# A change to a kernel

A Trainium2 kernel in raw Bass. Each change is traced through the code before it is run; then its result is given, and at the end why.

## The inputs

From the reference program:

~~~python
kernel_name = 'mk_seq_preln_d4_jaxref_r8_a78c78'
~~~

The reference program's inputs, by name, type and shape:

~~~text
L0_attn_x: float32 [16, 256, 128]
L0_attn_Wq: float32 [128, 1024]
L0_attn_Wk: float32 [128, 1024]
L0_attn_Wv: float32 [128, 1024]
L0_attn_Wg: float32 [128, 1024]
L0_attn_Wo: float32 [1024, 128]
L0_attn_w1: float32 [128, 342]
L0_attn_w2: float32 [128, 342]
L0_attn_w3: float32 [342, 128]
L0_attn_g_attn: float32 [128]
L0_attn_g_ffn: float32 [128]
L0_ffn_weight: float32 [128, 128]
L0_ffn_bias: float32 [128]
L1_attn_Wq: float32 [128, 128]
L1_attn_bq: float32 [128]
L1_attn_Wk: float32 [128, 128]
L1_attn_bk: float32 [128]
L1_attn_Wv: float32 [128, 128]
L1_attn_bv: float32 [128]
L1_attn_Wo: float32 [128, 128]
L1_attn_bo: float32 [128]
L1_ffn_wg: float32 [128, 8]
L1_ffn_w1: float32 [8, 128, 512]
L1_ffn_b1: float32 [8, 512]
L1_ffn_w2: float32 [8, 512, 128]
L1_ffn_b2: float32 [8, 128]
L2_attn_Wq: float32 [128, 128]
L2_attn_Wk: float32 [128, 128]
L2_attn_Wv: float32 [128, 128]
L2_attn_Wo: float32 [128, 128]
L2_ffn_ln1_g: float32 [128]
L2_ffn_ln1_b: float32 [128]
L2_ffn_w1: float32 [512, 128]
L2_ffn_b1: float32 [512]
L2_ffn_ln2_g: float32 [512]
L2_ffn_ln2_b: float32 [512]
L2_ffn_w2: float32 [128, 512]
L2_ffn_b2: float32 [128]
L3_attn_ln_gamma: float32 [128]
L3_attn_ln_beta: float32 [128]
L3_attn_W_in: float32 [128, 512]
L3_attn_b_in: float32 [512]
L3_attn_conv_w: float32 [4, 256]
L3_attn_conv_b: float32 [256]
L3_attn_W_x: float32 [256, 96]
L3_attn_W_dt: float32 [64, 256]
L3_attn_b_dt: float32 [256]
L3_attn_A_log: float32 [256, 16]
L3_attn_D: float32 [256]
L3_attn_W_out: float32 [256, 128]
L3_attn_b_out: float32 [128]
L3_ffn_router_w: float32 [128, 8]
L3_ffn_router_b: float32 [8]
L3_ffn_w1: float32 [8, 128, 512]
L3_ffn_b1: float32 [8, 512]
L3_ffn_w2: float32 [8, 512, 128]
L3_ffn_b2: float32 [8, 128]
L3_ffn_ln_g: float32 [128]
L3_ffn_ln_b: float32 [128]
~~~

## The kernel

This version passes the check below. Parts that the changes do not touch are left out, as marked.

~~~python
from contextlib import ExitStack
import concourse.bass as bass
import numpy as np
from concourse import mybir
F32 = mybir.dt.float32
BF16 = mybir.dt.bfloat16
I32 = mybir.dt.int32
U32 = mybir.dt.uint32
ALU = mybir.AluOpType
ACT = mybir.ActivationFunctionType
AXX = mybir.AxisListType.X
ds = bass.ds
P = 128
SEQ = 256
NSEQ = 16
NTILE = NSEQ * SEQ // P
# ... lines 17 to 21 left out
def wait_apart(eng, g, sem, value):
# ... lines 23 to 25 left out
    if eng is g.pool:
        eng.tensor_tensor(scrap, g.ones[:, 0:1], g.ones[:, 0:1], ALU.mult)
# ... lines 28 to 52 left out
def constants():
    c = {}
    t = np.arange(P)
# ... lines 56 to 58 left out
    same = (t // blk) == (u // blk)
    mid = np.where(same & (loc_t >= half) & (loc_u >= half) & (u <= t), 1.0, 0.0)
    mid -= np.where(same & (loc_t < half) & (loc_u < half) & (u > t), 1.0, 0.0)
    upto = np.where(u <= t, 1.0, 0.0)
    def from_to(a, b):
        return np.where((t.T >= a) & (t.T < b), 1.0, 0.0).reshape(P, 1)
    both = [from_to(half, blk), from_to(blk, blk + half)]
    first = both + [from_to(half, P), from_to(blk + half, P)]
    second = both + [from_to(0, half), from_to(0, blk + half)]
    c["gate_sums"] = np.stack([np.concatenate([mid] + ends, 1) for ends in (first, second)], 1)
# ... lines 69 to 74 stand in the diff
    spare = np.zeros((E_N * CAP1, ROW), np.int32)
    spare[:, P] = RESULTS + np.arange(E_N * CAP1)
    c["spare_rows"] = spare.view(np.float32)
    c["expert_order"] = np.broadcast_to(8.0 - np.arange(8), (P, 8))
    freq = np.exp(np.arange(0, 8, 2, dtype=np.float32) * np.float32(-np.log(10000.0) / 8))
    ang = (np.arange(SEQ, dtype=np.float32)[:, None] * freq).T
    rope = np.zeros((HD, RH, SEQ), np.float32)
    rope[0::2], rope[1::2] = np.cos(ang)[:, None, :], -np.sin(ang)[:, None, :]
    c["rope"] = rope.reshape(P, SEQ)
    c["max_rows"] = np.where((u % 64 < 24) & (u % 8 == np.arange(8)), 1.0, 0.0)
    r = u - DR
    c["part_sum"] = np.where((r >= 0) & (r < 3 * NS) & (r % NS == np.arange(NS)), 1.0, 0.0)
    c["part_signs"] = np.concatenate([np.where((r >= n * NS) & (r < 3 * NS), -1.0, 0.0) for n in (1, 2)], 1)
    own = np.where(t <= u, 0.0, -3e38)
    c["causal"] = np.concatenate([own, np.zeros((P, P)), own], 1)
    return {k: np.ascontiguousarray(v if v.dtype == np.int32 else v.astype(np.float32)) for k, v in c.items()}
# ... lines 91 to 94 left out
def load(nc, g):
    g.loaded = nc.alloc_semaphore("loaded")
    sig = Signals(nc, "load")
    sb = Space(nc, "load")
# ... lines 99 to 102 left out
    with nc.Block() as block:
# ... lines 104 to 108 left out
        def _(pool):
            pool.memset(g.ident[:, :], 0.0).then_inc(made, 1)
            pool.memset(g.neg_half[:, :], -0.5)
            pool.memset(g.ones[:, :], 1.0)
            pool.memset(g.zeros[:, :], 0.0)
            pool.wait_ge(made, 1)
            pool.affine_select(out=g.ident[:, :], in_=g.ident[:, :], compare_op=ALU.not_equal, fill=1.0,
# ... lines 116 to 126 left out
class Norm:
    def __init__(self, g, sb, sig, eps2=None):
# ... lines 129 to 134 left out
    def vector(self, dve):
# ... lines 136 to 139 left out
        if self.eps2 is None:
# ... lines 141 to 149 left out
    def gpsimd(self, pool):
# ... lines 151 to 153 left out
        if self.eps2 is not None:
# ... lines 155 to 162 left out
    def __init__(self, g, sb, sig, n=2):
# ... lines 164 to 179 left out
def gla(nc, g):
    sb, sig = Space(nc, "gla"), Signals(nc, "gla")
# ... lines 182 to 234 left out
        before = ORDER[i]
# ... lines 236 to 242 left out
    def pe_item(pe, s, k, item):
# ... lines 244 to 250 left out
        if kind == "h":
            pe.wait_ge(hn_ready, s + 1)
            for t in range(2):
                ins = pe.transpose(PB[:, t * P:(t + 1) * P], hn[:, t, :], g.ident[:, :])
# ... lines 255 to 279 left out
    def act_item(act, s, k, item):
# ... lines 281 to 290 left out
        if kind == "k" or kind == "q":
            psum, done, summed = (k_psum, ksq_ready, kss_ready) if kind == "k" else (q_psum, qsq_ready, qss_ready)
# ... lines 293 to 297 left out
            act.activation(sq[:, :], PB[:, :], ACT.Square).then_inc(done, 1)
# ... lines 299 to 304 left out
    def dve_item(dve, s, k, item):
# ... lines 306 to 315 left out
        if kind == "k" or kind == "q":
            done, summed = (ksq_ready, kss_ready) if kind == "k" else (qsq_ready, qss_ready)
            dve.wait_ge(done, s * 4 + (c + 1))
            dve.tensor_reduce(ss[:, int(kind == "k"), c // 2, (c % 2) * 8:(c % 2 + 1) * 8],
                              sq[:, :].rearrange("p (h d) -> p h d", d=DK), AXX, ALU.add).then_inc(summed, 1)
        if kind == "v":
# ... lines 322 to 324 left out
            dve.tensor_tensor(chunk_out(vs[k], c).rearrange("p (h d) -> p h d", d=DK),
                              PB[:, :].rearrange("p (h d) -> p h d", d=DK),
                              rnk[:, c // 2, (c % 2) * 8:(c % 2 + 1) * 8].unsqueeze(2).broadcast_to([P, 8, DK]),
# ... lines 328 to 404 left out
    def dve_factors(dve, s, hp):
# ... lines 406 to 409 left out
        def factor(t, col, n):
            return e[:, t, P + col:P + col + n].unsqueeze(2).broadcast_to([P, n, 64])
        def of_tiles(col):
            return e[:, :, P + col:P + col + 1].broadcast_to([P, 2, 64])
# ... lines 414 to 422 left out
    def dve_seen(dve, s, hp):
        b = hp % 2
        wait_apart(dve, g, s_psum, at(s, hp))
        for hd in range(2):
            dve.copy_predicated(sT[b][:, hd, 0:2 * P], g.seen[:, :], SC[hd][:, 0:2 * P]).then_inc(sc_ready, 1)
# ... lines 428 to 432 left out
    def turns(eng, start, body, end):
        for step in range(HP):
            start(eng, step)
        body(eng, 0, 0, 1)
        with eng.Fori(0, NSEQ // 2 - 1) as i:
# ... lines 438 to 475 left out
    with nc.Block() as block:
# ... lines 477 to 482 left out
        def _(dve):
# ... lines 484 to 486 left out
            dve.tensor_copy(identb[:, :], g.ident[:, :])
            dve.tensor_tensor(heads[:, :], g.ident[:, 0:16], g.ident[:, 16:32], ALU.add).then_inc(headed, 1)
            dve.wait_ge(headed, 1)
            dve.tensor_tensor(heads[:, :], heads[:, :], g.ident[:, 32:48], ALU.add).then_inc(headed, 1)
            dve.wait_ge(headed, 2)
            dve.tensor_copy(sel[:, :, :], heads[:, :].unsqueeze(2).broadcast_to([P, HEADS, DK]))
            for b in R:
                for t in (sT[b],):
                    flat = t[tuple([slice(None)] * len(t.shape))]
                    ins = dve.memset(flat, 0.0)
# ... lines 497 to 504 left out
        def _(pool):
# ... lines 506 to 512 left out
            def scales(s):
                for j, out, summed, bounded, done in ((1, rnk[:, :, :], kss_ready, kmax_ready, rnk_ready),
# ... lines 515 to 518 left out
                    pool.tensor_tensor(out, ss[:, j, :, :], halves(g.neg_half[:, 0:2 * HEADS]), ALU.pow)\
                        .then_inc(done, 1)
# ... lines 521 to 531 left out
            nothing = halves(g.zeros[:, 0:2 * HEADS])
            with pool.Fori(0, NSEQ // 2) as i:
# ... lines 534 to 551 left out
def swiglu(nc, g):
    sb, sig = Space(nc, "ffn"), Signals(nc, "ffn")
# ... lines 554 to 574 left out
    with nc.Block() as block:
# ... lines 576 to 581 left out
        def _(dve):
# ... lines 583 to 633 left out
            with dve.Fori(0, NSEQ // 2 - 1) as i:
# ... lines 635 to 640 left out
        def _(pool):
            with pool.Fori(0, NSEQ // 2) as i:
# ... lines 643 to 647 left out
        def _(act):
# ... lines 649 to 666 left out
            with act.Fori(0, NSEQ // 2 - 1) as i:
# ... lines 668 to 670 left out
        def _(pe):
            pe.wait_ge(prep, 2)
            def tokens(i):
                for u in U:
# ... lines 675 to 677 left out
                    for h in range(2):
                        ins = pe.transpose(T[u][:, h * P:(h + 1) * P], hn[u][:, h, :], g.ident[:, :])
# ... lines 680 to 702 left out
            with pe.Fori(1, NSEQ // 2 - 1) as i:
# ... lines 704 to 713 left out
    def step(self, f, apart=None):
        for u in self.items:
            if self.n:
                if apart:
                    wait_apart(self.eng, apart, self.sems[u], self.i * self.per + self.n)
                else:
                    self.eng.wait_ge(self.sems[u], self.i * self.per + self.n)
            f(u).then_inc(self.sems[u], 1)
        self.n += 1
# ... lines 723 to 726 left out
        ins = dve.tensor_scalar(out[:, h, :], g.x[:, ds(s * (2 * P) + h * P, P)], mean_of(g, s * 2 + h),
                                scale_of(scale, s * 2 + h), ALU.subtract, ALU.mult)
    return ins
MX_STEPS = 12
def mx_quantise(chain, x, y, amax, sc, z, r, t, n):
# ... lines 732 to 735 left out
    def wide(ap):
        return ap.unsqueeze(2).broadcast_to([P, n, 32])
    chain.step(lambda u: dve.tensor_reduce(amax[u][:, :], blocks(x[u]), AXX, ALU.max, apply_absolute_value=True))
    chain.step(lambda u: dve.tensor_scalar(sc[u][:, :], amax[u][:, :], float(np.float32(1 / 7.5)) / 8, 1e-30 / 8,
# ... lines 740 to 754 left out
    def ties(u):
        for k in range(3):
            ins = dve.tensor_scalar(t[u][:, k, 0:w], z[u][:, k, 0:w], 0.5 * 2 ** k, float(2 ** k), ALU.is_ge, ALU.mult)
# ... lines 758 to 764 left out
def mx_linear(nc, g):
    sb, sig = Space(nc, "mx"), Signals(nc, "mx")
# ... lines 767 to 783 left out
    with nc.Block() as block:
        @block.vector
        def _(dve):
# ... lines 787 to 793 left out
            flat = [xn[u][:, :, :].rearrange("p a b -> p (a b)") for u in U]
            def quantised(i):
# ... lines 796 to 800 left out
                mx_quantise(ch, flat, y, amax, sc, z, r, t, 8)()
# ... lines 802 to 811 left out
            with dve.Fori(0, NSEQ // 2 - 1) as i:
# ... lines 813 to 819 left out
        def _(act):
            with act.Fori(0, NSEQ // 2) as i:
# ... lines 822 to 825 left out
        def _(pe):
            pe.wait_ge(wq_steps, MX_STEPS + 2)
            pe.transpose(T[0][:, 0:P], g.mx_w[:, :], g.ident[:, :]).then_inc(wT_psum, 1)
            pe.wait_ge(wT_ready, 1)
            def product(i):
                for u in U:
                    pe.wait_ge(steps[u], i * (MX_STEPS + 3) + MX_STEPS + 3)
                    for h in range(2):
                        ins = pe.transpose(T[u][:, h * P:(h + 1) * P], xn[u][:, h, :], g.ident[:, :])
                    ins.then_inc(xT_psum[u], 1)
                for u in U:
# ... lines 837 to 839 left out
                    for h in range(2):
                        o = O[u][:, h * P:(h + 1) * P]
                        pe.matmul(o, xT[u][:, h * P:(h + 1) * P], wT[:, :], start=True, stop=False)
                        ins = pe.matmul(o, g.ones[0:1, :], g.mx_b[:, :], start=False, stop=True)
                    ins.then_inc(o_psum[u], 1)
            product(0)
            with pe.Fori(1, NSEQ // 2) as i:
# ... lines 847 to 849 left out
def causal_attention(nc, g):
    sb, sig = Space(nc, "ca"), Signals(nc, "ca")
# ... lines 852 to 854 left out
    QS = float(P) ** -0.5
# ... lines 856 to 874 left out
    with nc.Block() as block:
        @block.vector
        def _(dve):
# ... lines 878 to 884 left out
            def attended(i, more=True):
# ... lines 886 to 892 left out
                for u in U:
                    dve.wait_ge(sm_ready[u], i + 1)
                    dve.tensor_reduce(mx[u][:, 0:1], sm[u][:, 0:P], AXX, ALU.max)
                    dve.tensor_reduce(mx[u][:, 1:2], sm[u][:, P:3 * P], AXX, ALU.max).then_inc(mx_ready[u], 1)
# ... lines 897 to 923 left out
            with dve.Fori(0, NSEQ // 2 - 1) as i:
# ... lines 925 to 930 left out
        def _(act):
# ... lines 932 to 936 left out
            def attended(i, more=True):
# ... lines 938 to 942 left out
                for u in U:
                    act.wait_ge(nmx_ready[u], i + 1)
                    act.activation(sm[u][:, 0:P], sm[u][:, 0:P], ACT.Exp, bias=mx[u][:, 0:1],
                                   accum_out=sums[u][:, 0:1])
                    act.activation(sm[u][:, P:3 * P], sm[u][:, P:3 * P], ACT.Exp, bias=mx[u][:, 1:2],
                                   accum_out=sums[u][:, 1:2]).then_inc(p_ready[u], 1)
# ... lines 949 to 954 left out
            with act.Fori(0, NSEQ // 2 - 1) as i:
# ... lines 956 to 958 left out
        def _(pe):
            def tokens(i):
                for u in U:
                    pe.wait_ge(xn_ready[u], i + 1)
                    for h in range(2):
                        ins = pe.transpose(B[u][3][:, h * P:(h + 1) * P], xn[u][:, h, :], g.ident[:, :])
                    ins.then_inc(xT_psum[u], 1)
            def attended(i, more=True):
                for u in U:
# ... lines 968 to 973 left out
                    for h in range(2):
                        o = B[u][2][:, h * P:(h + 1) * P]
                        pe.matmul(o, xT[u][:, h * P:(h + 1) * P], g.l1_Wv[:, :], start=True, stop=False)
                        ins = pe.matmul(o, g.ones[0:1, :], g.l1_bv[:, :], start=False, stop=True)
# ... lines 978 to 983 left out
                for u in U:
                    pe.wait_ge(p_ready[u], i + 1)
                    for j in range(3):
                        ins = pe.transpose(B[u][0][:, j * P:(j + 1) * P], sm[u][:, j * P:(j + 1) * P], g.ident[:, :])
# ... lines 988 to 1005 left out
            with pe.Fori(1, NSEQ // 2 - 1) as i:
                attended(i)
            attended(NSEQ // 2 - 1, False)
    sb.close()
    sig.close()
E_N, HID = 8, 512
HC = HID // P
GT = 4
NGROUP = NTILE // GT
TOKENS = NTILE * P
CAP1 = 2 * ((TOKENS + E_N - 1) // E_N)
# ... lines 1017 to 1022 stand in the diff
    norm = Norm(g, sb, sig)
    xn = [sb(f"xn{u}", [P, 2, P]) for u in U]
    xT = [sb(f"xT{u}", [P, SEQ]) for u in U]
    rows = [g.xT[:, :], sb("rows", [P, NTILE * ROW])[:, :]]
    lg = sb("lg", [P, NTILE * E_N])
    xn_ready, xT_psum, xT_ready, kept0, kept1, lg_psum, lg_ready = (
        sig("xn", 2), sig("xTp", 2), sig("xT", 2), sig("kept0", 2), sig("kept1", 2), sig("lgp", 2), sig("lg", 2))
    T = [g.pb[2 * u] for u in U]
    L = [g.pb[2 * u + 1] for u in U]
    a3 = [sb(f"a{k}", [P, NTILE, E_N]) for k in range(8)]
    b2 = [sb(f"b{k}", [P, NTILE]) for k in range(6)]
    total = sb("total", [P, 3, NTILE * E_N])
    done, exp_ready, oh_ready, cum_psum, cum_ready = sig("done"), sig("exp"), sig("oh"), sig("cump"), sig("cum")
# ... lines 1036 to 1051 stand in the diff
        return ap[:, :].unsqueeze(2).broadcast_to([P, NTILE, E_N])
    def per_expert(ap):
        return ap.unsqueeze(1).broadcast_to([P, NTILE, E_N])
    def row_ids(k):
        return rows[k].rearrange("p (t c) -> p t c", c=ROW)[:, :, P].bitcast(I32)
    with nc.Block() as block:
        @block.vector
        def _(dve):
            norm.vector(dve)
            for k in range(2):
                dve.tensor_copy(row_ids(k), g.ids[:, k, :])
            def logits(i):
# ... lines 1064 to 1068 left out
                for u in U:
                    dve.wait_ge(lg_psum[u], i + 1)
                    dve.tensor_copy(lg[:, ds(i * (4 * E_N) + u * 2 * E_N, 2 * E_N)], L[u][:, 0:2 * E_N])\
                        .then_inc(lg_ready[u], 1)
            logits(0)
            with dve.Fori(1, NSEQ // 2) as i:
                logits(i)
            n = [0]
            def step(ins):
                n[0] += 1
                ins.then_inc(done, 1)
                dve.wait_ge(done, n[0])
            for u in U:
                dve.wait_ge(lg_ready[u], NSEQ // 2)
            lg3 = lg[:, :].rearrange("p (t e) -> p t e", e=E_N)
            pr, oh1, oh2, tmp, val, hit, over, even = a3
            m, s1, p1, p2, w1, w2 = b2
            step(dve.tensor_reduce(m[:, :], lg3, AXX, ALU.max))
            step(dve.tensor_tensor(pr[:, :, :], lg3, per_tile(m), ALU.subtract))
            dve.tensor_scalar(base[:, :], g.expert_order[:, :], -float(cap), 8.0 * cap - 1.0, ALU.mult, ALU.add)
            dve.tensor_scalar(spare[:, :, :], g.ids[:, :, :], float(E_N * cap), None, ALU.add)
            dve.wait_ge(exp_ready, 1)
            step(dve.tensor_reduce(s1[:, :], pr[:, :, :], AXX, ALU.add))
            step(dve.reciprocal(s1[:, :], s1[:, :]))
            step(dve.tensor_tensor(pr[:, :, :], pr[:, :, :], per_tile(s1), ALU.mult))
            for oh, top in ((oh1, p1), (oh2, p2)):
                step(dve.tensor_reduce(top[:, :], pr[:, :, :], AXX, ALU.max))
                step(dve.tensor_tensor(tmp[:, :, :], pr[:, :, :], per_tile(top), ALU.is_equal))
                step(dve.tensor_tensor(tmp[:, :, :], tmp[:, :, :], per_expert(g.expert_order[:, :]), ALU.mult))
                step(dve.tensor_reduce(m[:, :], tmp[:, :, :], AXX, ALU.max))
                step(dve.tensor_tensor(oh[:, :, :], tmp[:, :, :], per_tile(m), ALU.is_equal))
                if oh is oh1:
                    step(dve.scalar_tensor_tensor(out=pr[:, :, :], in0=oh[:, :, :], scalar=-2.0, in1=pr[:, :, :],
                                                  op0=ALU.mult, op1=ALU.add))
            step(dve.tensor_tensor(m[:, :], p1[:, :], p2[:, :], ALU.add))
            step(dve.reciprocal(m[:, :], m[:, :]))
            step(dve.tensor_tensor(w1[:, :], p1[:, :], m[:, :], ALU.mult))
            step(dve.tensor_tensor(w2[:, :], p2[:, :], m[:, :], ALU.mult))
# ... lines 1107 to 1140 stand in the diff
            else:
                dve.tensor_copy(hit[:, :, :], oh1[:, :, :]).then_inc(oh_ready, 1)
            def queued(k, oh, wk, chosen, place):
                step(dve.tensor_tensor(chosen, chosen, oh[:, :, :], ALU.mult))
                step(dve.tensor_tensor(place, place, per_expert(base[:, :]), ALU.add))
                step(dve.tensor_tensor(place, place, chosen, ALU.mult))
                step(dve.tensor_reduce(ok[:, :], chosen, AXX, ALU.add))
                step(dve.tensor_reduce(m[:, :], place, AXX, ALU.add))
                step(dve.tensor_tensor(g.gate[:, k, :], wk[:, :], ok[:, :], ALU.mult))
                step(dve.tensor_scalar(ok[:, :], ok[:, :], -1.0, 1.0, ALU.mult, ALU.add))
# ... lines 1151 to 1153 left out
            for k in range(2):
                dve.wait_ge(cum_psum, k + 1)
                step(dve.tensor_copy(total[:, 0, :], tot_bank[:, 0:256]))
                step(dve.tensor_copy(total[:, 2, :], cum_bank[:, 0:256]))
                tv = total[:, :, :].rearrange("p k (t e) -> p k t e", e=E_N)
                for e in range(E_N):
                    ins = dve.tensor_tensor_scan(tv[:, 1, :, e], tv[:, 0, :, e], g.zeros[:, 0:NTILE], 0.0,
                                                 ALU.add, ALU.add)
                step(ins)
                step(dve.tensor_copy(small[1 + k][:, :], tv[:, 1, NTILE - 1, :]))
                step(dve.tensor_tensor(total[:, 1, :], total[:, 1, :], total[:, 0, :], ALU.subtract))
                place = total[:, 2, :].rearrange("p (t e) -> p t e", e=E_N)
                step(dve.tensor_tensor(total[:, 2, :], total[:, 2, :], total[:, 1, :], ALU.add))
                if k:
                    step(dve.tensor_tensor(place, place, per_expert(small[1][:, :]), ALU.add))
                if not by_weight:
                    step(dve.tensor_scalar(tmp[:, :, :], place, cap + 0.5, None, ALU.is_le))
                    queued(k, (oh1, oh2)[k], (w1, w2)[k], tmp[:, :, :], place)
                elif k == 0:
                    step(dve.tensor_tensor(place2[:, :], total[:, 2, :], flat(over), ALU.mult))
                else:
                    step(dve.tensor_scalar(tmp[:, :, :], place, cap + 0.5, None, ALU.is_le))
                    step(dve.tensor_tensor(tmp[:, :, :], tmp[:, :, :], even[:, :, :], ALU.mult))
                    step(dve.tensor_tensor(place, place, tmp[:, :, :], ALU.mult))
                    step(dve.tensor_tensor(place2[:, :], place2[:, :], total[:, 2, :], ALU.add))
                    step(dve.tensor_tensor(over[:, :, :], over[:, :, :], tmp[:, :, :], ALU.add))
                    for j in range(2):
                        step(dve.tensor_copy(tmp[:, :, :], over[:, :, :]))
                        step(dve.tensor_copy(total[:, 2, :], place2[:, :]))
                        queued(j, (oh1, oh2)[j], (w1, w2)[j], tmp[:, :, :], place)
                dve.tensor_copy(small[3][:, :], small[1][:, :]).then_inc(cum_ready, 1)
        @block.gpsimd
        def _(pool):
            norm.gpsimd(pool)
            with pool.Fori(0, NSEQ // 2) as i:
# ... lines 1189 to 1204 left out
        def _(act):
            with act.Fori(0, NSEQ // 2) as i:
# ... lines 1207 to 1215 left out
            act.wait_ge(done, 2)
            act.activation(flat(a3[0]), flat(a3[0]), ACT.Exp).then_inc(exp_ready, 1)
        @block.tensor
        def _(pe):
            with pe.Fori(0, NSEQ // 2) as i:
                for u in U:
                    pe.wait_ge(xn_ready[u], i + 1)
                    for h in range(2):
                        ins = pe.transpose(T[u][:, h * P:(h + 1) * P], xn[u][:, h, :], g.ident[:, :])
                    ins.then_inc(xT_psum[u], 1)
                for u in U:
                    pe.wait_ge(xT_ready[u], i + 1)
                    for h in range(2):
                        o = L[u][:, h * E_N:(h + 1) * E_N]
                        ins = pe.matmul(o, xT[u][:, h * P:(h + 1) * P], w[:, :], start=True, stop=bias is None)
                        if bias is not None:
# ... lines 1232 to 1241 stand in the diff
                    pe.wait_ge(cum_ready, 1)
                oh = flat((a3[6], a3[7])[k] if by_weight else (a3[1], a3[2])[k])
                pe.matmul(cum_bank[:, 0:256], g.upto[:, :], oh, start=True, stop=True)
                pe.matmul(tot_bank[:, 0:256], g.ones[:, :], oh, start=True, stop=True).then_inc(cum_psum, 1)
    sb.close()
    sig.close()
def experts(nc, g, name, w1, b1, w2, b2, last, cap, queue, results):
    sb, sig = Space(nc, name), Signals(nc, name)
    TILES = cap // P
    HT = TILES // 2
    W = HT * P
    N = 2 * E_N
# ... lines 1254 to 1270 left out
    with nc.Block() as block:
        @block.sync
        def _(sp):
            for e in range(E_N):
# ... lines 1275 to 1291 left out
        def _(pool):
# ... lines 1293 to 1302 left out
            with pool.Fori(0, NGROUP) as i:
# ... lines 1304 to 1315 left out
        def _(pe):
            def turned(u):
# ... lines 1318 to 1321 left out
                for t in range(HT):
                    ins = pe.transpose(T[u % 2][:, t * P:(t + 1) * P], x[e % XR][:, half * HT + t, 0:P], g.ident[:, :])
# ... lines 1324 to 1341 left out
            turned(0)
            for u in range(N + 1):
                if u + 1 < N:
                    turned(u + 1)
# ... lines 1346 to 1350 left out
        def _(dve):
            def turned(u):
# ... lines 1353 to 1356 left out
            def result(u):
# ... lines 1358 to 1360 left out
                dve.tensor_tensor(y[u % YR][:, :, :], Y[u % 2][:, 0:W].rearrange("p (t d) -> p t d", d=P),
                                  b2[:, u // 2, :].unsqueeze(1).broadcast_to([P, HT, P]), ALU.add).then_inc(y_ready, 1)
            turned(0)
            for u in range(N + 1):
                if u + 1 < N:
                    turned(u + 1)
                if u:
                    result(u - 1)
            flat = acc[:, :, :].rearrange("p t d -> p (t d)")
            for i in range(NGROUP):
# ... lines 1371 to 1400 left out
                if last:
# ... lines 1402 to 1408 left out
                    dve.tensor_tensor(acc[:, :, :], acc[:, :, :],
                                      g.l3_ln_g[:, :].unsqueeze(1).broadcast_to([P, GT, P]), ALU.mult)\
                        .then_inc(ln_ready, 1)
                    dve.wait_ge(ln_ready, i * 4 + 2)
                    dve.tensor_tensor(acc[:, :, :], acc[:, :, :],
                                      g.l3_ln_b[:, :].unsqueeze(1).broadcast_to([P, GT, P]), ALU.add)\
                        .then_inc(ln_ready, 1)
                    dve.wait_ge(ln_ready, i * 4 + 3)
                    dve.tensor_tensor(g.x[:, cols], flat, g.x[:, cols], ALU.add).then_inc(ln_ready, 1)
# ... lines 1418 to 1424 left out
def router3(nc, g):
    router(nc, g, "r3", g.r3_w, g.r3_b, True, CAP3, g.queue3)
def experts3(nc, g):
    experts(nc, g, "e3", g.e3_w1, g.e3_b1, g.e3_w2, g.e3_b2, True, CAP3, g.queue3, g.results3)
# ... lines 1429 to 1438 left out
        step = places[1] - places[0] if len(places) > 1 else 1
# ... lines 1440 to 1445 left out
def rope_attention(nc, g):
    sb, sig = Space(nc, "ra"), Signals(nc, "ra")
    norm = Norm(g, sb, sig)
    fin = Finish(g, sb, sig, 1)
    SC = float(HD) ** -0.5
# ... lines 1451 to 1481 left out
    def pe_tokens(pe, n):
# ... lines 1483 to 1485 left out
        for h in range(2):
            ins = pe.transpose(PR[0][:, h * P:(h + 1) * P], xn[:, h, :], g.ident[:, :])
# ... lines 1488 to 1515 left out
    def pe_scores(pe, s, k, p, a):
# ... lines 1517 to 1521 left out
        for t in range(2):
            out = SB[a][:, t * 256:(t + 1) * 256]
            pe.matmul(out, kk[k][rows, p, t * P:(t + 1) * P], qz[k][rows, p, :], start=True, stop=False)
            ins = pe.matmul(out, max_of[every, p:p + 1].broadcast_to([64, P]), neg[k][every, :],
# ... lines 1526 to 1537 left out
    def pe_heads(pe, s):
        pe.wait_ge(cs0_ready, s + 1)
        pe.wait_ge(cs1_ready, s + 1)
        for t in range(2):
            for a in range(4):
                ins = pe.transpose(PR[t][:, a * P:(a + 1) * P], cs[:, a, t * P:(t + 1) * P], g.ident[:, :])
        ins.then_inc(ct_psum, 1)
    def pe_normalised(pe, s):
        pe.wait_ge(cn_ready, s + 1)
        for t in range(2):
            ins = pe.transpose(PR[0][:, t * P:(t + 1) * P], cn[:, t, :], g.ident[:, :])
# ... lines 1549 to 1567 left out
        for step in range(RP):
# ... lines 1569 to 1606 left out
    def dve_rotate(dve, n):
# ... lines 1608 to 1610 left out
        dve.tensor_tensor(halves(qk[:, :]), halves(PR[1][:, :]),
                          g.rope[:, :].unsqueeze(1).broadcast_to([P, 2, SEQ]), ALU.mult).then_inc(rope_ready, 1)
    def dve_maxima(dve, n, p):
        for a in range(2):
            dve.wait_ge(m_psum, n * RH + (2 * p + a + 1))
            dve.tensor_reduce(mx[:, :, a, p], halves(MX[a]), AXX, ALU.max).then_inc(mx_ready, 1)
# ... lines 1617 to 1629 left out
    def dve_divided(dve, s):
# ... lines 1631 to 1636 left out
        for t in range(2):
            ins = dve.tensor_tensor(cn[:, t, :].rearrange("p (h d) -> p h d", h=RH), views[t][:, :, 0:HD],
                                    rinv[:, t, :].unsqueeze(2).broadcast_to([P, RH, HD]), ALU.mult)
# ... lines 1640 to 1655 left out
        for step in range(RP):
# ... lines 1657 to 1704 left out
        for step in range(RP):
# ... lines 1706 to 1722 left out
    def turns(eng, start, body, end):
        start(eng)
        body(eng, 0, 0, True, True)
        with eng.Fori(0, (NSEQ - 4) // 3) as i:
# ... lines 1727 to 1731 left out
    with nc.Block() as block:
        @block.sync
        def _(sp):
            def spread(n, k):
                D = g.rope_rows[k]
                ready = (hi_ready, mid_ready, low_ready)
                for part, side, (at, many, step) in WRITES:
                    sp.wait_ge(ready[part], n + 1)
                    rows = D[side, at:at + (many - 1) * step + 1:step].rearrange("j r c -> r j c")
                    sp.dma_start(rows, parts[part][:, side * 256:(side + 1) * 256].unsqueeze(1)
                                 .broadcast_to([P, many, 256])).then_inc(written, 16)
# ... lines 1743 to 1745 left out
                for side, to in ((1, kk[k]), (0, qz[k])):
                    rows = D[side].rearrange("j (r a p) c -> a (j r) p c", a=2, p=RP)
                    for a in range(2):
                        sp.dma_start(to[64 * a:64 * a + KR, :, :], rows[a]).then_inc(copied, 16)
# ... lines 1750 to 1756 left out
        def _(dve):
# ... lines 1758 to 1761 left out
            dve.tensor_copy(identb[:, :], g.ident[:, :]).then_inc(zeroed, 1)
# ... lines 1763 to 1766 left out
        def _(pool):
# ... lines 1768 to 1780 left out
            with pool.Fori(1, NSEQ) as n:
# ... lines 1782 to 1792 left out
def ternary_mlp(nc, g):
    sb, sig = Space(nc, "tm"), Signals(nc, "tm")
# ... lines 1795 to 1801 left out
    unit = sb("unit", [P, 2])
# ... lines 1803 to 1822 left out
    with nc.Block() as block:
        @block.vector
        def _(dve):
            norm.vector(dve)
            n = [0]
            def step(ins):
                n[0] += 1
                ins.then_inc(prep, 1)
                dve.wait_ge(prep, n[0])
# ... lines 1832 to 1848 left out
            dve.tensor_copy(scale[:, :], unit[:, :]).then_inc(w_ready, 1)
# ... lines 1850 to 1927 left out
        def _(pe):
            pe.wait_ge(prep, 1)
            pe.matmul(g.pb[7][:, 0:2], g.ones[:, :], part[:, :], start=True, stop=True).then_inc(sum_psum, 1)
# ... lines 1931 to 1937 left out
            pe.matmul(g.pb[5][:, 0:P], g.ones[0:1, :], g.l2_b2[:, :], start=False, stop=True).then_inc(fold_psum, 1)
            pe.wait_ge(prep, 16)
            def tokens(i):
                for u in U:
                    pe.wait_ge(xn_ready[u], i + 1)
                    for h in range(2):
                        ins = pe.transpose(B[u][0][:, h * P:(h + 1) * P], xn[u][:, h, :], g.ident[:, :])
                    ins.then_inc(xT_psum[u], 1)
            def mlp(i, more=True):
# ... lines 1947 to 1962 left out
                for u in U:
                    pe.wait_ge(a2_ready[u], i + 1)
                    for h in range(2):
                        ins = pe.matmul(B[u][3][:, h * 256 + W2:h * 256 + W2 + 1], a2s[u][:, h * P:(h + 1) * P],
                                        g.ones[:, 0:1], start=True, stop=True)
# ... lines 1968 to 1970 left out
            with pe.Fori(1, NSEQ // 2 - 1) as i:
# ... lines 1972 to 1977 left out
def mamba(nc, g):
    sb, sig = Space(nc, "mb"), Signals(nc, "mb")
# ... lines 1980 to 2149 left out
    def pe_prepare(pe, s, k, stage):
        if stage == 0:
# ... lines 2152 to 2154 left out
            for h in range(2):
                ins = pe.transpose(TB[:, h * P:(h + 1) * P], xn[:, h, :], g.ident[:, :])
# ... lines 2157 to 2161 left out
        if stage in (1, 2):
# ... lines 2163 to 2166 left out
            ins = pe.matmul(UB[:, c * 256:c * 256 + 3], g.ident[:, :], edge[:, c, 0:3], start=False, stop=True)
# ... lines 2168 to 2185 left out
        if stage == 7:
            pe.wait_ge(rest_ready, s + 1)
            for h in range(2):
                ins = pe.transpose(TB[:, h * P:(h + 1) * P], xd[:, h * P:(h + 1) * P], g.ident[:, :])
            ins.then_inc(bT_psum, 1)
        if stage == 6:
            pe.wait_ge(du_ready, s + 1)
            pe.wait_ge(bT_ready, s + 1)
            for h in range(2):
                for c in range(ND):
                    ins = pe.transpose(TB[:, h * DI + c * P:h * DI + (c + 1) * P], z[:, c, h * P:(h + 1) * P],
                                       g.ident[:, :])
# ... lines 2198 to 2206 left out
    def dve_read(dve, s, grp):
# ... lines 2208 to 2211 left out
        dve.tensor_tensor(hc[grp % 2][:, :, :, :], hs[grp % 2][:, :, :, :],
                          RC[grp % 2][:, :].rearrange("p (n t) -> p n t", n=2).unsqueeze(2)
                          .broadcast_to([P, 2, ND, SEQ]), ALU.mult).then_inc(hc_ready, 1)
# ... lines 2215 to 2259 left out
    def pe_inputs(pe, s, n):
# ... lines 2261 to 2263 left out
        for c in range(ND):
            for h in range(2):
                ins = pe.transpose(DB[n % 2][:, c * 256 + h * P:c * 256 + (h + 1) * P],
                                   w[n % RH][:, h, c * P:(c + 1) * P], g.ident[:, :])
        ins.then_inc(dbu_psum, 1)
    def pe_broadcast(pe, s, k, grp):
        if grp == 0:
            pe.wait_ge(bc_ready, s + 1)
        for j in range(2):
            col = 2 * grp + j
            ins = pe.matmul(RC[grp % 2][:, j * 256:(j + 1) * 256], sel[:, col:col + 1].broadcast_to([P, P]),
                            bc[k][:, :], start=True, stop=True)
        ins.then_inc(bc_psum, 1)
    def pe_sum(pe, s, grp):
# ... lines 2278 to 2280 left out
        for j in range(2):
            n = 2 * grp + j
            ins = pe.matmul(YB[:, :], g.ident[:, :], hc[grp % 2][:, j, :, :].rearrange("p c t -> p (c t)"),
                            start=(n == 0), stop=(n == NS - 1))
        ins.then_inc(y_psum, 1)
    def pe_out(pe, s, k):
# ... lines 2287 to 2289 left out
        for h in range(2):
# ... lines 2291 to 2293 left out
            ins = pe.matmul(o, g.ones[0:1, :], g.b_out[:, :], start=False, stop=True)
# ... lines 2295 to 2300 left out
    def turns(start, body, end):
        def run(eng):
            start(eng)
            body(eng, 0, 0, 1)
            with eng.Fori(0, NSEQ // 2 - 1) as i:
# ... lines 2306 to 2314 left out
    def dve_body(dve, s, k, nxt):
        for n in range(NS):
# ... lines 2317 to 2323 left out
            if n == GATE and nxt is not None:
# ... lines 2325 to 2334 left out
            if nxt is not None and n in DVE_WHEN:
# ... lines 2336 to 2353 left out
    def act_body(act, s, k, nxt):
        for n in range(NS):
            if n == 0 and nxt is not None:
# ... lines 2357 to 2359 left out
            elif nxt is not None:
# ... lines 2361 to 2363 left out
            if nxt is not None and n in ACT_WHEN:
                for stage in ACT_WHEN[n]:
                    act_prepare(act, nxt, 1 - k, stage)
            if nxt is None and n == 4:
# ... lines 2368 to 2378 left out
    def pe_body(pe, s, k, nxt):
        for n in range(NS):
            if n + 2 < NS:
                pe_inputs(pe, s, n + 2)
            elif nxt is not None:
# ... lines 2384 to 2387 left out
            if n % 2 == 0 and n:
# ... lines 2389 to 2391 left out
                elif nxt is not None:
# ... lines 2393 to 2395 left out
            if nxt is not None and n in PE_WHEN:
# ... lines 2397 to 2477 left out
    sig = Signals(nc, "store")
# ... lines 2479 to 2488 left out
def program(nc, ins, consts, out):
    g = Globals()
    ctx = ExitStack()
    with ctx:
        def sb(name, shape, dt=F32):
            return ctx.enter_context(nc.sbuf_tensor(name, shape, dt))
# ... lines 2495 to 2499 left out
        g.ident, g.neg_half, g.ones = sb("ident", [P, P]), sb("neg_half", [P, NTILE]), sb("ones", [P, P])
        g.scrap, g.waits, g.pool = sb("scrap", [P, 64]), 0, nc.gpsimd
        g.zeros, g.xT, g.gate = sb("zeros", [P, NTILE]), sb("rows_or_y", [P, NTILE * ROW]), sb("gate", [P, 2, NTILE])
        def dram(name, rows, cols):
            return nc.dram_tensor(name, (rows, cols), F32, kind="Internal").ap()
        g.queue1, g.queue3 = dram("queue1", E_N * CAP1 + RESULTS, ROW), dram("queue3", E_N * CAP3 + RESULTS, ROW)
        g.results1, g.results3 = dram("results1", RESULTS + E_N * CAP1, P), dram("results3", RESULTS + E_N * CAP3, P)
# ... lines 2507 to 2511 left out
            g.loads.append((t[tuple([slice(None)] * len(shape))], src))
            return t
        def whole(t):
            return t[tuple([slice(None)] * len(t.shape))]
        def column(name, v):
            n = v.shape[0]
            return weight(name, v.rearrange("(p k) -> p k", k=1), [n, 1])
        def row(name, v):
            return weight(name, v.rearrange("(a n) -> a n", a=1), [1, v.shape[0]])
# ... lines 2521 to 2526 stand in the diff
        g.Wq = weight("Wq", ins["L0_attn_Wq"], [P, HEADS * DK])
        g.Wk = weight("Wk", ins["L0_attn_Wk"], [P, HEADS * DK])
        g.Wv = weight("Wv", ins["L0_attn_Wv"], [P, HEADS * DK])
        g.Wg = weight("Wg", ins["L0_attn_Wg"], [P, HEADS * DK])
        g.Wo = weight("Wo", ins["L0_attn_Wo"].rearrange("(c p) n -> p c n", p=P), [P, HP, P])
        g.w1 = weight("w1", ins["L0_attn_w1"], [P, DFF])
        g.w2 = weight("w2", ins["L0_attn_w2"], [P, DFF])
        g.w3 = weight("w3", ins["L0_attn_w3"].rearrange("(c p) n -> p c n", p=FW), [FW, FC, P])
        g.g_attn = column("g_attn", ins["L0_attn_g_attn"])
        g.g_ffn = column("g_ffn", ins["L0_attn_g_ffn"])
        g.ids = const("ids")
# ... lines 2538 to 2544 left out
        def spread(name, v):
            return weight(name, v.rearrange("(a n) -> a n", a=1).broadcast_to([P, v.shape[0]]), [P, v.shape[0]])
        g.l1_bo = spread("l1_bo", ins["L1_attn_bo"])
        def expert_weights(name, w1, b1, w2, b2):
            return (weight(name + "_w1", w1.rearrange("e p h -> p e h"), [P, E_N, HID]),
                    weight(name + "_b1", b1, [P, E_N, HC]),
                    weight(name + "_w2", w2.rearrange("e (c p) d -> p e c d", p=P), [P, E_N, HC, P]),
                    weight(name + "_b2", b2.rearrange("(a e) d -> a e d", a=1).broadcast_to([P, E_N, P]), [P, E_N, P]))
        g.r1_w = weight("r1_w", ins["L1_ffn_wg"], [P, E_N])
        g.e1_w1, g.e1_b1, g.e1_w2, g.e1_b2 = expert_weights("e1", *(ins["L1_ffn_" + n] for n in ("w1", "b1", "w2", "b2")))
        g.moe_loads, g.loads = g.loads[-4:], g.loads[:-4]
        g.r3_w, g.r3_b = weight("r3_w", ins["L3_ffn_router_w"], [P, E_N]), row("r3_b", ins["L3_ffn_router_b"])
        g.e3_w1, g.e3_b1, g.e3_w2, g.e3_b2 = g.e1_w1, g.e1_b1, g.e1_w2, g.e1_b2
        g.expert_loads = [(whole(g.e3_w1), ins["L3_ffn_w1"].rearrange("e p h -> p e h")),
                          (whole(g.e3_b1), ins["L3_ffn_b1"]),
                          (whole(g.e3_w2), ins["L3_ffn_w2"].rearrange("e (c p) d -> p e c d", p=P)),
                          (whole(g.e3_b2), ins["L3_ffn_b2"].rearrange("(a e) d -> a e d", a=1)
                           .broadcast_to([P, E_N, P]))]
# ... lines 2563 to 2584 left out
        for to, rows in ((g.queue1, E_N * CAP1), (g.queue3, E_N * CAP3)):
            g.loads.append(tuple(a[0:rows, :].rearrange("(p j) c -> p (j c)", p=P) for a in (to, consts["spare_rows"])))
        for to in (g.results1, g.results3):
            g.loads.append((to[0:RESULTS, :].rearrange("(j p) c -> p j c", p=P),
                            consts["empty"].unsqueeze(1).broadcast_to([P, RESULTS // P, P])))
# ... lines 2590 to 2592 left out
def laid_out(inputs):
    a = {k: np.asarray(v) for k, v in inputs.items()}
    def down(v):
        return v.reshape(-1, P).T
    for n in ("L1_ffn_b1", "L3_ffn_b1"):
        a[n] = a[n].reshape(E_N, HC, P).transpose(2, 0, 1)
    for n in ("L2_attn_Wq", "L2_attn_Wk", "L2_attn_Wv", "L2_attn_Wo"):
        a[n] = a[n].T
    for n in ("L2_attn_Wq", "L2_attn_Wk"):
        a[n] = np.repeat(a[n].reshape(P, P // 2, 2)[:, :, 0], 2, axis=1)[:, rope_order()]
# ... lines 2603 to 2610 left out
def kernel(**inputs):
# ... lines 2612 to 2614 left out
    arrays, ins, consts = {}, {}, {}
    for name, a in laid_out(inputs).items():
        a = np.ascontiguousarray(a)
        arrays[f"in_{name}"] = a
        ins[name] = nc.dram_tensor(f"in_{name}", a.shape, mybir.dt.from_np(a.dtype), kind="ExternalInput").ap()
# ... lines 2620 to 2626 left out
~~~

## The check

Each version is built for the chip and then run in the instruction-level simulator with its race detector on. The run must end, and the outputs must be finite and agree with the reference within bounds. A version can fail by a data race, a semaphore race, a deadlock, NaN or inf, wrong values, a read of memory that it has not written, or a refusal by the build. The simulator fills memory that was never written with NaN and refuses most reads of bytes that still belong to an earlier tile.

## Change 1, to the kernel above

~~~diff
--- before.py
+++ after.py
@@ -69,6 +69,7 @@
     seen = (t >= u).astype(np.int32)
     c["seen"] = np.concatenate([seen, seen], 1).astype(np.int32)
     c["upto"] = upto
+    c["same_expert"] = np.where(t % E_N == u % E_N, 1.0, 0.0)
     ids = np.arange(RESULTS).reshape(2, NTILE, P).transpose(2, 0, 1)
     c["ids"] = ids
     c["empty"] = np.zeros((P, P))
@@ -1017,6 +1018,7 @@
 CAP3 = int(TOKENS * 1.5 / E_N)
 ROW = P + 1
 RESULTS = 2 * TOKENS
+CANDS = 3
 def router(nc, g, name, w, bias, by_weight, cap, queue):
     sb, sig = Space(nc, name), Signals(nc, name)
     U = range(2)
@@ -1036,16 +1038,18 @@
     hit_ready, cnt_psum = sig("hit"), sig("cntp")
     slots_ready, sent = sig("slots"), nc.alloc_semaphore(f"{name}_sent")
     small = [sb(f"s{k}", [P, E_N]) for k in range(4)]
-    bit, prefix, cand, keep = [sb(f"i{k}", [P, E_N], I32) for k in range(4)]
-    worth = sb("worth", [P, E_N])
-    hits, ones = sb("hits", [P, E_N], BF16), sb("ones", [P, P], BF16)
+    unit, cand, keep = [sb(f"i{k}", [P, CANDS], I32) for k in range(3)]
+    prefix, gain = sb("prefix", [P, 1], I32), sb("gain", [P, 1], I32)
+    worth, counts = sb("worth", [P, CANDS]), sb("counts", [P, CANDS])
+    by_expert, seen, limit = sb("by_expert", [P, 2 * P]), sb("seen", [P, 2 * P]), sb("limit", [P, E_N])
+    val_ready, turned_psum, found, limit_psum = sig("val"), sig("turned"), sig("found"), sig("limitp")
     base = sb("base", [P, E_N])
     place2 = sb("place2", [P, NTILE * E_N])
     ok, spare = sb("ok", [P, NTILE]), sb("spare", [P, 2, NTILE])
     slot = [sb(f"slot{k}", [P, NTILE], U32) for k in range(2)]
     cum_bank, tot_bank, cnt_bank = g.pb[4], g.pb[5], g.pb[6]
-    BITS = 30
-    PER_BIT = 6
+    STEPS = 15
+    PER_STEP = 6
     def flat(ap):
         return ap[:, :, :].rearrange("p t e -> p (t e)")
     def per_tile(ap):
@@ -1107,34 +1111,39 @@
             if by_weight:
                 step(dve.tensor_tensor(val[:, :, :], oh1[:, :, :], per_tile(w1), ALU.mult))
                 step(dve.tensor_tensor(tmp[:, :, :], oh2[:, :, :], per_tile(w2), ALU.mult))
-                step(dve.tensor_tensor(val[:, :, :], val[:, :, :], tmp[:, :, :], ALU.add))
-                step(dve.memset(prefix[:, :], 0))
-                step(dve.memset(bit[:, :], 1 << (BITS - 1)))
-                step(dve.memset(worth[:, :], float(1 << BITS)))
-                step(dve.tensor_copy(ones[:, :], g.ones[:, :]))
+                dve.tensor_tensor(val[:, :, :], val[:, :, :], tmp[:, :, :], ALU.add).then_inc(val_ready, 1)
+                dve.memset(prefix[:, :], 0)
+                for j in range(CANDS):
+                    dve.memset(unit[:, j:j + 1], (j + 1) << (2 * STEPS - 2))
+                step(dve.memset(worth[:, :], float(1 << (2 * STEPS - 2))))
+                dve.wait_ge(turned_psum, 1)
+                step(dve.tensor_copy(by_expert[:, :], cnt_bank[:, 0:2 * P]))
                 so_far = n[0]
-                with dve.Fori(0, BITS) as b:
+                with dve.Fori(0, STEPS) as b:
                     def after(k):
-                        dve.wait_ge(done, b * PER_BIT + (so_far + k))
-                    dve.tensor_tensor(cand[:, :], prefix[:, :], bit[:, :], ALU.bitwise_or).then_inc(done, 1)
+                        dve.wait_ge(done, b * PER_STEP + (so_far + k))
+                    dve.tensor_tensor(cand[:, :], prefix[:, 0:1].broadcast_to([P, CANDS]), unit[:, :],
+                                      ALU.bitwise_or).then_inc(done, 1)
                     after(1)
-                    dve.tensor_tensor(hit[:, :, :], val[:, :, :], per_expert(cand[:, :].bitcast(F32)), ALU.is_ge)\
-                        .then_inc(done, 1)
-                    after(2)
-                    with nc.allow_low_precision(reason="counts up to 32 are exact in bf16"):
-                        dve.tensor_reduce(hits[:, :], hit[:, :, :].rearrange("p t e -> p e t"), AXX, ALU.add)\
-                            .then_inc(hit_ready, 1)
-                    dve.tensor_scalar(bit[:, :], bit[:, :], 1, None, ALU.logical_shift_right).then_inc(done, 1)
-                    dve.tensor_scalar(worth[:, :], worth[:, :], 0.5, None, ALU.mult).then_inc(done, 1)
-                    after(4)
+                    for j in range(CANDS):
+                        ins = dve.tensor_scalar(seen[:, :], by_expert[:, :], cand[:, j:j + 1].bitcast(F32), 0.0,
+                                                ALU.is_ge, ALU.add, accum_out=counts[:, j:j + 1])
+                    ins.then_inc(hit_ready, 1)
+                    dve.tensor_scalar(unit[:, :], unit[:, :], 2, None, ALU.logical_shift_right).then_inc(done, 1)
                     dve.wait_ge(cnt_psum, b + 1)
-                    dve.scalar_tensor_tensor(out=keep[:, :], in0=cnt_bank[:, 0:E_N], scalar=CAP3 - 0.5,
+                    dve.scalar_tensor_tensor(out=keep[:, :], in0=tot_bank[:, 0:CANDS], scalar=CAP3 - 0.5,
                                              in1=worth[:, :], op0=ALU.is_ge, op1=ALU.mult).then_inc(done, 1)
+                    after(3)
+                    dve.tensor_scalar(worth[:, :], worth[:, :], 0.25, None, ALU.mult).then_inc(done, 1)
+                    dve.tensor_reduce(gain[:, :], keep[:, :], AXX, ALU.add).then_inc(done, 1)
                     after(5)
-                    dve.tensor_tensor(prefix[:, :], prefix[:, :], keep[:, :], ALU.bitwise_or).then_inc(done, 1)
+                    dve.tensor_tensor(prefix[:, :], prefix[:, :], gain[:, :], ALU.bitwise_or).then_inc(done, 1)
                     after(6)
-                n[0] = so_far + BITS * PER_BIT
-                thr = per_expert(prefix[:, :].bitcast(F32))
+                n[0] = so_far + STEPS * PER_STEP
+                dve.tensor_copy(small[0][:, 0:1], g.zeros[:, 0:1]).then_inc(found, 1)
+                dve.wait_ge(limit_psum, 1)
+                step(dve.tensor_copy(limit[:, :], cnt_bank[:, 0:E_N]))
+                thr = per_expert(limit[:, :])
                 step(dve.tensor_tensor(over[:, :, :], val[:, :, :], thr, ALU.is_gt))
                 dve.tensor_tensor(even[:, :, :], val[:, :, :], thr, ALU.is_equal).then_inc(oh_ready, 1)
                 dve.wait_ge(oh_ready, 1)
@@ -1232,10 +1241,18 @@
                             ins = pe.matmul(o, g.ones[0:1, :], bias[:, :], start=False, stop=True)
                     ins.then_inc(lg_psum[u], 1)
             if by_weight:
-                with pe.Fori(0, BITS) as b:
+                pe.wait_ge(val_ready, 1)
+                for h in range(2):
+                    ins = pe.transpose(cnt_bank[:, h * P:(h + 1) * P], flat(a3[4])[:, h * P:(h + 1) * P],
+                                       g.ident[:, :])
+                ins.then_inc(turned_psum, 1)
+                with pe.Fori(0, STEPS) as b:
                     pe.wait_ge(hit_ready, b + 1)
-                    pe.matmul(cnt_bank[:, 0:E_N], ones[:, :], hits[:, :], start=True, stop=True)\
+                    pe.matmul(tot_bank[:, 0:CANDS], g.same_expert[:, :], counts[:, :], start=True, stop=True)\
                         .then_inc(cnt_psum, 1)
+                pe.wait_ge(found, 1)
+                pe.transpose(cnt_bank[:, 0:P], prefix[:, 0:1].bitcast(F32).broadcast_to([P, P]), g.ident[:, :])\
+                    .then_inc(limit_psum, 1)
             pe.wait_ge(oh_ready, 1)
             for k in range(2):
                 if k:
@@ -2521,6 +2538,7 @@
         def const(name, dt=F32):
             return weight("c_" + name, consts[name], list(consts[name].shape), dt)
         g.gate_sums, g.seen = const("gate_sums"), const("seen", I32)
+        g.same_expert = const("same_expert")
         g.causal, g.upto, g.expert_order = const("causal"), const("upto"), const("expert_order")
         g.part_sum, g.part_signs = const("part_sum"), const("part_signs")
         g.rope, g.max_rows = const("rope"), const("max_rows")
~~~

### Trace

1. The diff, hunk by hunk.
 - `constants`: adds `same_expert`.
 - Module: `CANDS = 3`.
 - Router allocations: `bit`, `hits` and `ones` go. `unit`, `cand` and `keep` are [P,3] I32, and `prefix` and `gain` are [P,1] I32. `worth` and `counts` are [P,3], `by_expert` and `seen` [P,256], and `limit` [P,8], all F32. The semaphores `val_ready`, `turned_psum`, `found` and `limit_psum` are new. 30 one-bit steps become 15 two-bit steps, `PER_STEP = 6`.
 - DVE: a new search on `tot_bank` (pb[6-1] = pb[5]), with `cnt_bank` (pb[6]) for the two turns.
 - PE: two transposes, 15 matmuls, one transpose of `prefix`.
 - `program`: loads `g.same_expert`.

2. The constant. `c["max_rows"]` compares `u % 8 == np.arange(8)` to give a [P,8] table and `t.T` is reshaped to (P,1), so u is a column and t a row. `np.where(t % E_N == u % E_N, 1.0, 0.0)` is then [128,128], symmetric, so the orientation of lhsT does not matter. `const` appends it to `g.loads` through `weight`, ahead of the cut `g.loads[-4:]` that follows the expert weights, so that cut still takes the same four entries. The constant dictionary reaches `consts` in lines left out. SBUF growth is 512 bytes kept throughout and about 2 KiB in each router, less the removed tiles. No total can be formed.

3. First turn. `pr, oh1, oh2, tmp, val, ...= a3`, so `a3[4]` is `val`. The DVE add ends with `.then_inc(val_ready, 1)`, and PE does `pe.wait_ge(val_ready, 1)` before reading. Columns are t*8+e. Column h*128+p lands on partition p, whose expert is p%8 because 128 is a multiple of 8. Each expert has 16 partitions of 256 values, 4096 tokens in all. The output is 256 fp32 = 1 KiB, within one bank. `turned_psum` rises on the second transpose, and the Trainium skill's TensorE page says matmuls complete in program order, so it covers both halves. DVE waits for 1 and copies `cnt_bank[:, 0:2 * P]`. Does the turn keep the bits, which the later equality needs? The Trainium skill's PSUM page says that transposes write the input dtype uncast; both sides are F32. The values stay comparable bit for bit.

4. Initial state. `unit[:, j]` is (j+1)<<28: 2^28, 2^29, 3*2^28, all exact as fp32 and below 2^31. `worth` is 2^28. `step(dve.memset(worth...))` and the following `step(copy)` wait on later instructions of the same in-order queue, so `prefix` and `unit` are complete before `cand` reads them. No first read finds unwritten bytes: `counts`, `keep`, `gain` and `seen` are all written in the trip before their reads.

5. Count of `done` in one trip, with base B = so_far + 6b: `cand` gives B+1, `unit` shift B+2, `keep` B+3, `worth` B+4, `gain` B+5, `prefix` B+6. The waits are 1, 3, 5, 6. Trip 0 ends at so_far+6, trip 7 at so_far+48, trip 14 at so_far+90. `n[0] = so_far + STEPS * PER_STEP` is so_far+90. The counts agree. The `val` add and most memsets no longer touch `done`, and `so_far = n[0]` is taken after them, so nothing shifts. ACT's `act.wait_ge(done, 2)` lies before this region.

6. RAW inside a trip. `after(1)` precedes the three reads of `cand` as a pointer scalar, as the Vector page's warning about a stale [P,1] scalar demands. The unit shift follows the completed `cand`. `after(3)` precedes `gain` reading `keep` and also the rewrite of `worth`. `after(5)` precedes `gain`'s read by `prefix`. `after(6)` precedes the next `cand`. Each closes.

7. The counting instruction. Three `tensor_scalar` calls write the same `seen` without a wait. Is that WAW unordered? All are the same shape on the strict FIFO DVE queue, and nothing reads `seen`; each accumulator goes to its own `counts` column. The increment is on the third, whose completion follows the first two. Operands: in0 is SBUF, the first scalar a [P,1] F32 view, the second an immediate; `value >= cand` is 0 or 1, and add is the accumulating op, so at most 256 per partition. The sum is exact.

8. Handshake of the loop. PE trip b waits `hit_ready` b+1, reads `counts`, writes `tot_bank[:, 0:3]`, raises `cnt_psum` to b+1. DVE waits b+1, then `keep` reads the bank. Trip 0 has 1 and 1, trip 7 has 8 and 8, trip 14 has 15 and 15. Could matmul b+1 overwrite the bank under `keep`? Its `hit_ready` comes only after DVE passed `after(3)`, so `keep` is complete. Could DVE rewrite `counts` under matmul b? It has already waited for `cnt_psum` b+1. Two engines never meet in bank 5. Each matmul has `start=True, stop=True`, so no sum carries over. out[m,n] adds `counts` over the 16 partitions with the same m%8: at most 4096, exact.

9. Arithmetic of the search. `prefix` has zero bits under the pair being tried, so OR equals addition. Thresholds rise with j, so the passing candidates are the first k of 3. `keep` holds k copies of `worth`, `gain` is k*worth, at most 3*2^28, exact in the fp32 ALU. Then OR into `prefix`. `worth` falls 2^28, 2^26, ... 2^0, and `unit` 3<<28 ... 3. At trip 7 both sit at shift 14. After trip 14 all 30 bits are settled, the same range as `BITS = 30`. `keep` has [P,3] for output, PSUM input and `worth`; one PSUM tensor input only, which is allowed.

10. `dve.tensor_reduce(gain, keep, AXX, ALU.add)` writes I32 without `allow_low_precision`. The removed reduce into BF16 had that guard. Could the builder refuse an int32 sum? The Trainium skill does not say. Numerically the output is 4 bytes wide and every value is exact; the residual doubt is only about the builder's own check. It stays a risk without a printed line against it.

11. Return turn. After `after(6)` of the last trip, `dve.tensor_copy(small[0][:, 0:1], g.zeros[:, 0:1]).then_inc(found, 1)`; `prefix` is complete by then, and the printed router lines read only `small[1]`, `small[2]` and `small[3]`. PE waits `found` 1 and transposes `prefix` broadcast over 128 columns: out[p,j] = prefix[j], so columns 0 to 7 on every partition hold experts 0 to 7, as partition j belongs to expert j%8. The mamba code's `sel[:, col:col + 1].broadcast_to([P, P])` shows a step-0 operand feeding the array. The earlier read of `cnt_bank` ended before the loop. DVE waits `limit_psum` 1 before copying, and `step` orders `limit` before `over` and `even`. The copied bits equal `prefix`, so `is_equal` still matches a real value.

12. Cycles. The PE order is val_ready, turned, 15 trips, found, limit, oh_ready. The DVE order is the mirror. For router 1, `by_weight` is false on both engines, so no new wait is executed. Afterwards `tot_bank` is rewritten by the `oh` matmul only after `oh_ready`, long after the last `keep`. Removed names `hits`, `ones` and `bit` have no printed reader left.

13. Forecast. Semaphore counts, bank ownership and bit arithmetic all close. The riskiest new access is PE rewriting `tot_bank` each trip while DVE reads it; `after(3)` before the next `hit_ready` closes it. What remains is the int32 sum of step 10 and the unformed space total. A pass is expected.

Verdict before the run: it passes the check (chance of passing: 75 in 100).

### Result

The version was refused by the build.

~~~text
ValueError: Not accumulating in float32! This might be a precision bug. Fix or silence `with nc.allow_low_precision(reason=...):`
  line 2609, in program: layer(nc, g)
  line 1443, in router3: router(nc, g, "r3", g.r3_w, g.r3_b, True, CAP3, g.queue3)
  line 1062, in router: @block.vector
  line 1138, in _: dve.tensor_reduce(gain[:, :], keep[:, :], AXX, ALU.add).then_inc(done, 1)
~~~

## Trying a fix

Step 10 found this fault. The message's line 1138 is its `tensor_reduce` of `keep` into `gain`, reached through `router3` at line 1443, and float32 is what that int32 sum lacks. The repair supplies an F32 sum and one exact cast before the integer OR.

~~~diff
--- before.py
+++ after.py
@@ -1039,6 +1039,7 @@
     slots_ready, sent = sig("slots"), nc.alloc_semaphore(f"{name}_sent")
     small = [sb(f"s{k}", [P, E_N]) for k in range(4)]
-    unit, cand, keep = [sb(f"i{k}", [P, CANDS], I32) for k in range(3)]
-    prefix, gain = sb("prefix", [P, 1], I32), sb("gain", [P, 1], I32)
+    unit, cand = [sb(f"i{k}", [P, CANDS], I32) for k in range(2)]
+    keep, gain = sb("keep", [P, CANDS]), sb("gain", [P, 1])
+    prefix, bit = sb("prefix", [P, 1], I32), sb("bit", [P, 1], I32)
     worth, counts = sb("worth", [P, CANDS]), sb("counts", [P, CANDS])
     by_expert, seen, limit = sb("by_expert", [P, 2 * P]), sb("seen", [P, 2 * P]), sb("limit", [P, E_N])
@@ -1050,5 +1051,5 @@
     cum_bank, tot_bank, cnt_bank = g.pb[4], g.pb[5], g.pb[6]
     STEPS = 15
-    PER_STEP = 6
+    PER_STEP = 7
     def flat(ap):
         return ap[:, :, :].rearrange("p t e -> p (t e)")
@@ -1138,6 +1139,8 @@
                     dve.tensor_reduce(gain[:, :], keep[:, :], AXX, ALU.add).then_inc(done, 1)
                     after(5)
-                    dve.tensor_tensor(prefix[:, :], prefix[:, :], gain[:, :], ALU.bitwise_or).then_inc(done, 1)
+                    dve.tensor_copy(bit[:, :], gain[:, :]).then_inc(done, 1)
                     after(6)
+                    dve.tensor_tensor(prefix[:, :], prefix[:, :], bit[:, :], ALU.bitwise_or).then_inc(done, 1)
+                    after(7)
                 n[0] = so_far + STEPS * PER_STEP
                 dve.tensor_copy(small[0][:, 0:1], g.zeros[:, 0:1]).then_inc(found, 1)
~~~

`keep` and `gain` are now F32, so the sum accumulates in float32. Its values, 0 to 3 times a power of two, cast exactly into I32 `bit`. The trip raises `done` seven times, matching `PER_STEP = 7`, and `after(6)` and `after(7)` order the cast and the OR. Space grows by one [P, 1] tile. What weighs most is a second fault that the refusal hid, such as the unordered writes of `seen` or the step-0 transpose of `prefix`. Chance of passing: 75 in 100.

The patched version failed with a data race.

~~~text
RaceCondition: Single-core race (core 0)
WRITE(r3_seen) without proper synchronization with prior op WRITE(r3_seen) which is DVE instruction #5072, but this WRITE is only synchronized with DVE instructions through #5071.
Prior Instruction I-13885 : DVE TensorScalarPtr wait:S[r3_done]>=R[DVE_tmp_13882] out=[dt.float32@r3_seen_set:[[256, 128], [1, 256]], dt.float32@r3_counts_set:[[3, 128], [1, 1]]] in=[dt.float32@r3_by_expert_set:[[256, 128], [1, 256]], dt.float32@r3_i1_set:[[3, 128], [1, 1]], 0] op0=AluOpType.is_ge reverse0=False op1=AluOpType.add reverse1=False apply_transpose=False is_tensor_scalar_addr=False is_scalar_tensor_tensor=False is_tensor_tensor_scan=False negate_second_output=False 
[cut]
~~~

### A second try, on top of the first

The refusal is gone, and the first try's `keep`, `gain` and `bit` are not named; a race that the refusal hid now shows. In the loop of change 1 three `tensor_scalar` calls write all 256 columns of `seen`, and only the third has an increment, on `hit_ready`. DVE instruction #5072, `I-13885`, writes `r3_seen`, and the next write is synchronised only through #5071. Step 7 of the trace leaned on queue order, which the detector does not take as ordering. A repair can give the three calls of one trip disjoint outputs, or a wait or an explicit drain between each pair. The F32 tiles `hit`, `over` and `even` have the same 256 columns and are not printed as read before the search ends, so they can take the unused output without more space or a new count. Across trips, the `cnt_psum` wait follows the third call's increment.

~~~diff
--- before.py
+++ after.py
@@ -1043,5 +1043,5 @@
     prefix, bit = sb("prefix", [P, 1], I32), sb("bit", [P, 1], I32)
     worth, counts = sb("worth", [P, CANDS]), sb("counts", [P, CANDS])
-    by_expert, seen, limit = sb("by_expert", [P, 2 * P]), sb("seen", [P, 2 * P]), sb("limit", [P, E_N])
+    by_expert, limit = sb("by_expert", [P, 2 * P]), sb("limit", [P, E_N])
     val_ready, turned_psum, found, limit_psum = sig("val"), sig("turned"), sig("found"), sig("limitp")
     base = sb("base", [P, E_N])
@@ -1128,5 +1128,6 @@
                     after(1)
                     for j in range(CANDS):
-                        ins = dve.tensor_scalar(seen[:, :], by_expert[:, :], cand[:, j:j + 1].bitcast(F32), 0.0,
+                        ins = dve.tensor_scalar(flat((hit, over, even)[j]), by_expert[:, :],
+                                                cand[:, j:j + 1].bitcast(F32), 0.0,
                                                 ALU.is_ge, ALU.add, accum_out=counts[:, j:j + 1])
                     ins.then_inc(hit_ready, 1)
~~~

Within a trip no tile is written twice without a wait. The next trip's calls follow `cnt_psum`, which PE raises after `hit_ready`, so they are ordered behind all three earlier ones. `over` and `even` get their real values only after the loop, and the space total falls by 1 KiB. Semaphore counts stay as they were. What remains is a further fault behind this one, in the bits carried by the transposes or in the left-out lines. Chance of passing: 80 in 100.

The patched version passed the check.

The run confirms both repairs under the check; the patched version was not run on a chip. They cure the faults, keep the two-bit search and add no wait between the three calls. Whether `keep` also had to be F32 was not tested alone. The last forecast's "no tile is written twice without a wait" is false: the three calls write `counts` without a wait, each in its own column.

## Why change 1 failed

The rule for the first fault comes from the message and the line it names: an add `tensor_reduce` that does not accumulate in float32 must be fixed or explicitly guarded. Before the change the search's add reduce, into the BF16 tile `hits`, carried such a guard.

The second fault has its own rule. Off TensorE, two writes of the same bytes need an order that the detector can follow, even on one engine and even where nothing reads them. The strict FIFO queue alone did not satisfy it. Before the change each trip wrote `hit` once, and the `after` waits and the `cnt_psum` wait stood before the next trip's write. The change put three writes of one scratch tile between two waits. Their results in `seen` are not read, and each sum goes to its own `counts` column, so the order of those writes could not alter the search. Giving each call its own tile cures the fault for the check.

On a chip. The build refuses this version, so no program exists and nothing reaches a chip.

The trace in hindsight. Step 10 reached the deciding line and asked the right question: "Could the builder refuse an int32 sum?" It then set the question aside as "a risk without a printed line against it". There was such a line. The same diff removes `with nc.allow_low_precision(reason="counts up to 32 are exact in bf16"):` around an add reduce that was equally exact. Exactness had therefore not excused that reduce from needing a guard, yet step 10 offered it in favour of the new one. Step 13 then forecast a pass.

Step 7 closed three unwaited writes of one `seen` tile on FIFO order, equal shapes and the lack of a reader. The first try's run reported those writes as a race, so this was a second fault that step 13 also missed. The patched version still raises `hit_ready` only on the third call and passed, which agrees with the step's reading that the third completes after the first two.

Step 11 says the printed router lines read `small[1]`, `small[2]` and `small[3]`. They read only `small[1]`; the other two are only written. Its conclusion about `small[0]` stands.

To carry over. When a change brings in an add reduction, check its output's dtype. If it is the output of an add `tensor_reduce` and not float32, as with this int32 `gain`, and no `allow_low_precision` guard stands around the call, expect the builder to object even where the arithmetic is exact. When one write per wait becomes several on an engine other than TensorE, give each its own bytes, or a wait or an explicit drain, even for scratch that nothing reads.
